# A change to a kernel

A Trainium2 kernel in raw Bass. Each change is traced through the code before it is run; then its result is given, and at the end why.

## The inputs

The reference program's inputs, by name, type and shape:

~~~text
x: float32 [1, 2048, 256]
ctx_1024: float32 [1, 1601, 256]
L0_xattn_w_q: float32 [256, 256]
L0_xattn_b_q: float32 [256]
L0_xattn_w_k: float32 [256, 256]
L0_xattn_b_k: float32 [256]
L0_xattn_w_v: float32 [256, 256]
L0_xattn_b_v: float32 [256]
L0_xattn_w_o: float32 [256, 256]
L0_xattn_b_o: float32 [256]
L0_ffn_wq: float32 [256, 256]
L0_ffn_wk: float32 [256, 256]
L0_ffn_wv: float32 [256, 256]
L0_ffn_wo: float32 [256, 256]
L0_ffn_w_router: float32 [256, 8]
L0_ffn_wg: float32 [8, 256, 704]
L0_ffn_wu: float32 [8, 256, 704]
L0_ffn_wd: float32 [8, 704, 256]
L0_ffn_g1: float32 [256]
L0_ffn_g2: float32 [256]
L1_xattn_Wq: float32 [256, 256]
L1_xattn_Wkv: float32 [256, 512]
L1_xattn_Wout: float32 [256, 256]
L1_xattn_bout: float32 [256]
L1_ffn_router_w: float32 [8, 256]
L1_ffn_router_b: float32 [8]
L1_ffn_w1: float32 [8, 256, 1024]
L1_ffn_b1: float32 [8, 1024]
L1_ffn_w2: float32 [8, 1024, 256]
L1_ffn_b2: float32 [8, 256]
L1_ffn_gamma: float32 [256]
L1_ffn_beta: float32 [256]
~~~

## The kernel

This version passes the check below. Parts that the changes do not touch are left out, as marked.

~~~python
from contextlib import ExitStack
import concourse.bass as bass
from concourse import mybir
ALU = mybir.AluOpType
ACT = mybir.ActivationFunctionType
F32 = mybir.dt.float32
BF16 = mybir.dt.bfloat16
AX_X = mybir.AxisListType.X
P = 128
S = 2048
C = 1601
D = 256
H = 16
DK = D // H
KH = D // P
NT = S // P
NC = -(-C // P)
QB = 512
NB = S // QB
SPB = QB // P
G = 4
NG = H // G
VW = 32
E = 8
# ... lines 25 to 27 left out
SCALE = DK ** -0.5
# ... lines 29 to 32 left out
PEAK_ROW = 6 * DK
SCORE_ROWS = PEAK_ROW + 3
# ... lines 35 to 40 left out
def build(nc, a, out):
    with ExitStack() as ctx:
# ... lines 43 to 51 left out
        X = sb("X", [P, NT, D])
        XN = sb("XN", [P, NT, D])
        identity = sb("identity", [P, P])
        identity16 = sb("identity16", [P, P], BF16)
        mask_qk = sb("mask_qk", [P, P], BF16)
# ... lines 57 to 63 left out
        COL = {"q0": 0, "k0": 1, "g1": 2, "g2": 3}
        ARENA = 43000
        arena = sb("arena", [P, ARENA])
        PS = ctx.enter_context(nc.psum_tensor("PS", [P, 8, QB], F32))
        def carver():
            at = [0]
            def take(*shape, dt=F32):
# ... lines 71 to 74 left out
                part = arena[:, at[0]:at[0] + words]
                at[0] += words
                assert at[0] <= ARENA, at[0]
# ... lines 78 to 81 left out
        WEIGHTS = {"q0": D, "k0": D, "v0": D, "o0": D, "q1": D, "q1_turned": D, "k1": D, "k1_turned": D, "v1": D,
                   "o1": D, "q2": D, "kv2": 2 * D, "o2": D, "router": E}
        class Weights:
            def __init__(self, take, *names):
                self.at = {name: take(KH, WEIGHTS[name]) for name in names}
                self.landed = sem("weights_landed")
            def __getitem__(self, name):
                return self.at[name]
            def sp(self, eng):
                for name, dst in self.at.items():
                    eng.dma_start(dst, a[f"w_{name}"].rearrange("(k p) n -> p k n", p=P)).then_inc(self.landed, 16)
            def wait(self, eng):
                eng.wait_ge(self.landed, 16 * len(self.at))
        q_parts = [scratch(f"q_parts{i}", (3, D, S), BF16) for i in range(3)]
        k_parts_ctx = {i: scratch(f"k_parts_ctx{i}", (3, D, C), BF16) for i in (0, 2)}
# ... lines 97 to 101 left out
        class Setup:
# ... lines 103 to 113 left out
            def act(self, eng):
                pass
            def pe(self, eng):
                pass
            def dve(self, eng):
                eng.wait_ge(self.loaded, 16 * 5)
                eng.tensor_copy(identity16[:], identity[:])
                eng.tensor_copy(mask_qk[:], self.masks[:, 0, :])
# ... lines 122 to 125 left out
        class Turn:
            def __init__(self, sources, dst, gain=None):
                self.sources, self.dst, self.gain = sources, dst, gain
                self.turned, self.copied = sem("turn_turned"), sem("turn_copied")
                self.jobs = [(b, half) for b in range(0, len(sources), SPB) for half in range(KH)]
            def pe(self, eng):
                for n, (b, half) in enumerate(self.jobs):
                    if n >= 2:
                        eng.wait_ge(self.copied, n - 1)
                    for i, (src, r) in enumerate(self.sources[b:b + SPB]):
# ... lines 136 to 138 left out
            def act(self, eng):
                for n, (b, half) in enumerate(self.jobs):
                    w = sum(r for _, r in self.sources[b:b + SPB])
                    eng.wait_ge(self.turned, n + 1)
                    scale = 1.0 if self.gain is None else self.gain[:, half:half + 1]
                    eng.activation(self.dst[:, half, b * P:b * P + w], PS[:, n % 2, 0:w], ACT.Identity,
                                   scale=scale).then_inc(self.copied, 1)
        class Project:
            def __init__(self, take, src, jobs, value_jobs, cos=None, sin=None):
                self.src, self.jobs, self.value_jobs, self.cos, self.sin = src, jobs, value_jobs, cos, sin
                self.full = take(4, QB)
                self.parts = take(4, 3, QB, dt=BF16)
                self.values = take(2 * H, VW).rearrange("p (s h) w -> p s h w", s=2)
                self.values_set = sem("project_values_set")
                self.rope = take(2, QB) if cos is not None else None
# ... lines 154 to 164 left out
                self.steps = max(len(jobs), len(value_jobs))
            def pe(self, eng):
                for n in range(self.steps):
                    if n < len(self.jobs):
                        j = self.jobs[n]
                        if n >= 3:
                            eng.wait_ge(self.full_ready, n - 2)
                        for bank, w in ((n % 3, j["w"]), (3 + n % 3, j.get("turned"))):
                            if w is None:
# ... lines 174 to 179 left out
                    if n < len(self.value_jobs):
# ... lines 181 to 184 left out
                        for k in range(KH):
                            last = eng.matmul(dst, self.src[:, k, v["c0"]:v["c0"] + r], v["w"][:, k, :],
                                              start=(k == 0), stop=(k == KH - 1 and v["bias"] is None))
                        if v["bias"] is not None:
                            last = eng.matmul(dst, ones[0:1, 0:r], v["bias"], start=False, stop=True)
                        last.then_inc(self.value_projected, 1)
            def act(self, eng):
                eng.wait_ge(self.values_set, 2)
                for n in range(max(self.steps, len(self.jobs) + 1)):
                    if n < len(self.jobs):
                        j = self.jobs[n]
# ... lines 196 to 198 left out
                        eng.activation(self.parts[:, n % 4, 0, 0:j["n"]], self.full[:, n % 4, 0:j["n"]],
                                       ACT.Copy).then_inc(self.high_ready, 1)
                    if 1 <= n <= len(self.jobs):
                        m = n - 1
                        w = self.jobs[m]["n"]
                        eng.wait_ge(self.rest_ready, m + 1)
                        eng.activation(self.parts[:, m % 4, 1, 0:w], self.full[:, m % 4, 0:w],
# ... lines 206 to 214 left out
            def dve(self, eng):
                turned = 0
                for n in range(len(self.jobs) + 2):
                    if n < len(self.jobs):
                        j = self.jobs[n]
# ... lines 220 to 223 left out
                        if j.get("turned") is not None:
# ... lines 225 to 236 left out
                        elif j.get("bias") is not None:
# ... lines 238 to 242 left out
                    if 1 <= n <= len(self.jobs):
                        m = n - 1
                        w = self.jobs[m]["n"]
                        eng.wait_ge(self.high_ready, m + 1)
                        eng.tensor_tensor(self.full[:, m % 4, 0:w], self.full[:, m % 4, 0:w],
                                          self.parts[:, m % 4, 0, 0:w], ALU.subtract).then_inc(self.rest_ready, 1)
                    if n >= 2:
                        m = n - 2
                        w = self.jobs[m]["n"]
                        eng.wait_ge(self.middle_ready, m + 1)
                        eng.tensor_tensor(self.parts[:, m % 4, 2, 0:w], self.full[:, m % 4, 0:w],
                                          self.parts[:, m % 4, 1, 0:w], ALU.subtract).then_inc(self.low_ready, 1)
# ... lines 255 to 258 left out
            def sp(self, eng):
                for n in range(self.steps):
# ... lines 261 to 267 left out
                    if n < len(self.jobs):
                        j = self.jobs[n]
                        eng.wait_ge(self.low_ready, n + 1)
                        dst = j["dst"][:, j["half"] * P:(j["half"] + 1) * P, j["c0"]:j["c0"] + j["n"]]
                        eng.dma_start(dst.rearrange("a p c -> p a c"),
                                      self.parts[:, n % 4, :, 0:j["n"]]).then_inc(self.parts_stored[n % 4], 16)
                for i in range(4):
                    eng.wait_ge(self.parts_stored[i], 16 * len(range(i, len(self.jobs), 4)))
                for i in range(2):
                    eng.wait_ge(self.value_stored[i], 16 * len(range(i, len(self.value_jobs), 2)))
        def feature_jobs(w, dst, width, scale=1.0, bias=None, turned=None):
            return [dict(w=w, turned=turned, bias=None if bias is None else bias[:, half:half + 1], scale=scale,
                         dst=dst, half=half, c0=c0, n=min(QB, width - c0))
                    for c0 in range(0, width, QB) for half in range(KH)]
        def value_jobs(w, dst, width, bias=None):
            return [dict(w=w, bias=bias, dst=dst, c0=c0, rows=min(P, width - c0)) for c0 in range(0, width, P)]
        class Context:
            def __init__(self):
# ... lines 286 to 289 left out
                self.turn = Turn([(self.rows[:, t], min(P, C - t * P)) for t in range(NC)], turned)
                self.weights = weights = Weights(take, "k0", "v0", "kv2")
                kv2 = weights["kv2"]
                self.project = Project(
                    take, turned,
                    feature_jobs(weights["k0"], k_parts_ctx[0], C, bias=cols[:, COL["k0"], :])
                    + feature_jobs(kv2[:, :, 0:D], k_parts_ctx[2], C),
                    value_jobs(weights["v0"], v_ctx[0], C, bias=rows[:, ROW["v0"], :])
                    + value_jobs(kv2[:, :, D:2 * D], v_ctx[2], C))
            def sp(self, eng):
                full = C // P
                eng.dma_start(self.rows[:, 0:full, :], a["ctx"][0:full * P, :].rearrange("(t p) d -> p t d", p=P)
                              ).then_inc(self.loaded, 16)
                eng.dma_start(self.rows[0:C - full * P, full, :], a["ctx"][full * P:C, :]).then_inc(self.loaded, 16)
                self.weights.sp(eng)
                self.project.sp(eng)
            def pe(self, eng):
                eng.wait_ge(self.loaded, 32)
                self.turn.pe(eng)
                eng.wait_ge(self.turn.copied, len(self.turn.jobs))
# ... lines 310 to 318 left out
        class Normalize:
# ... lines 320 to 331 left out
            def dve(self, eng):
                steps = 0
                if self.layer:
                    eng.tensor_reduce(stats[:, 0, :], self.x, AX_X, ALU.add).then_inc(self.step, 1)
# ... lines 336 to 339 left out
                    steps = 2
                for n in range(self.rounds):
                    is_rms = self.rms and n == self.rounds - 1
                    eng.wait_ge(self.squared, n + 1)
                    eng.tensor_reduce(stats[:, 2, :], self.squares, AX_X, ALU.add).then_inc(self.step, 1)
                    steps += 1
                    eng.wait_ge(self.step, steps)
# ... lines 347 to 351 left out
            def act(self, eng):
                for n in range(self.rounds):
                    if n == 0 and self.layer:
                        eng.wait_ge(self.centred, 1)
                    elif n:
# ... lines 357 to 362 left out
        class Prepare:
            def __init__(self, i):
# ... lines 365 to 372 left out
                self.weights = weights = Weights(take, *(("q0",), ("q1", "q1_turned", "k1", "k1_turned", "v1"),
                                                         ("q2", "kv2"))[i])
                if i == 0:
                    jobs, values_of = feature_jobs(weights["q0"], q_parts[0], S, SCALE, cols[:, COL["q0"], :]), []
                    self.project = Project(take, turned, jobs, values_of)
                elif i == 1:
                    self.tables = take(2, S)
                    self.tables_loaded = sem("prep1_tables_loaded")
                    jobs = (feature_jobs(weights["q1"], q_parts[1], S, SCALE, turned=weights["q1_turned"])
                            + feature_jobs(weights["k1"], k_parts_own[1], S, turned=weights["k1_turned"]))
                    self.project = Project(take, turned, jobs, value_jobs(weights["v1"], v_own[1], S),
                                           cos=self.tables[:, 0], sin=self.tables[:, 1])
                else:
                    jobs = (feature_jobs(weights["q2"], q_parts[2], S, SCALE)
                            + feature_jobs(weights["kv2"][:, :, 0:D], k_parts_own[2], S))
                    self.project = Project(take, turned, jobs,
                                           value_jobs(weights["kv2"][:, :, D:2 * D], v_own[2], S))
            def sp(self, eng):
                self.weights.sp(eng)
                if self.tables_loaded is not None:
                    eng.dma_start(self.tables, a["rope"].rearrange("m p s -> p m s")).then_inc(self.tables_loaded, 16)
                self.project.sp(eng)
            def pe(self, eng):
                eng.wait_ge(self.norm.done, self.norm.rounds)
                self.turn.pe(eng)
                eng.wait_ge(self.turn.copied, len(self.turn.jobs))
# ... lines 399 to 404 left out
            def dve(self, eng):
                self.norm.dve(eng)
                if self.tables_loaded is not None:
# ... lines 408 to 412 left out
        class Attention:
            BLOCKS = 2 * NB
            def __init__(self, i, has_ctx, has_own):
                self.i, self.has_ctx, self.has_own = i, has_ctx, has_own
                name = "attention"
                self.own0 = C + C % 2 if has_ctx else 0
                self.keys = self.own0 + (S if has_own else 0)
                self.nctx = NC if has_ctx else 0
                self.nv = self.nctx + (NT if has_own else 0)
                take = carver()
                self.k = [take(G, self.keys, dt=BF16) for _ in range(2)]
                self.v = [take(self.nv, G, VW) for _ in range(2)]
                self.q = [take(G, QB, dt=BF16) for _ in range(NB)]
                self.probs = [[take(2, QB) for _ in range(2)] for _ in range(2)]
                self.sums = [take(QB) for _ in range(2)]
                self.attended = XN[:] if i != 1 else take(NT, D)
                self.peaks = take(SPB * G, 8)
                self.peak = take(3, SPB * G)
                self.peak_parts = take(P // (SPB * G), SPB * G, dt=BF16)
                self.peak_rows = take(P, dt=BF16)
                self.inverse = take(SPB, G)
                self.kv_landed = [sem(f"{name}_kv_landed{i}") for i in range(2)]
                self.q_landed = [sem(f"{name}_q_landed{i}") for i in range(NB)]
                self.ones_set = sem(f"{name}_ones_set")
                self.ring_ready = sem(f"{name}_ring_ready")
                self.ring_read = sem(f"{name}_ring_read")
                self.peaks_split = sem(f"{name}_peaks_split")
                self.peaks_copied = sem(f"{name}_peaks_copied")
                self.peaks_landed = sem(f"{name}_peaks_landed")
                self.scores_ready = sem(f"{name}_scores_ready")
                self.probs_ready = sem(f"{name}_probs_ready")
                self.probs_used = sem(f"{name}_probs_used")
                self.sums_copied = sem(f"{name}_sums_copied")
# ... lines 446 to 483 stand in the diff
                        yield what, n, x, start
                        start += 1
                    else:
                        yield what, n, x, None
            def ring_bank(self, r):
# ... lines 489 to 516 stand in the diff
                    for t in range(SPB * (b + 1)):
                        units.append((self.own0 + t * P, P, self.nctx + t, max(0, t - SPB * b) * P, t >= SPB * b))
                return units
            def before(self, n, of):
                return sum(len(of[m % NB]) for m in range(n))
            def attended_count(self, it, n):
                return it * self.units_loop + self.before(n + 1, self.units) + 2
# ... lines 524 to 530 stand in the diff
                            kv = 16 * self.kv_loads
# ... lines 532 to 539 stand in the diff
                    last.then_inc(self.ring_ready, 1)
                def turn_peaks(it, n, r):
                    eng.wait_ge(self.peaks_split, it * self.BLOCKS + n + 1)
                    eng.wait_ge(self.ring_read, it * self.ring_loop + r + 1)
                    eng.transpose(PS[:, self.ring_bank(r), :].bitcast(BF16)[:, 0:P],
                                  self.peak_parts[:, :, :].rearrange("p a b -> p (a b)"),
                                  identity16[:]).then_inc(self.ring_ready, 1)
                def scores(it, n, u, pair):
                    b, par = n % NB, n // NB
                    count = self.before(n, self.units) + u
                    k0, r, _, q0, masked = self.units[b][u]
                    if u == 0 and pair == 0:
                        eng.wait_ge(self.peaks_landed, it * (16 * self.BLOCKS) + 16 * (n + 1))
                    eng.wait_ge(self.probs_ready, it * (2 * self.units_loop) + 2 * count + pair + 1)
                    for h in range(2):
                        j = 2 * pair + h
                        last = eng.matmul(PS[0:r, j, q0:QB], self.k[par][0:SCORE_ROWS, j, k0:k0 + r],
                                          self.q[b][0:SCORE_ROWS, j, q0:QB], start=True, stop=not masked)
                        if masked:
                            last = eng.matmul(PS[:, j, q0:q0 + P], identity16[:], mask_kq[:], start=False, stop=True)
                    last.then_inc(self.scores_ready, 1)
                def attend(it, n, u):
                    b, par = n % NB, n // NB
                    count = self.before(n, self.units) + u
                    _, r, t, q0, _ = self.units[b][u]
                    eng.wait_ge(self.probs_ready, it * (2 * self.units_loop) + 2 * count + 4)
                    if u == 0:
                        eng.wait_ge(self.sums_copied, it * self.BLOCKS + n + 1)
                    for j in range(G):
                        last = eng.matmul(PS[VW * j:VW * (j + 1), 6, q0:QB], self.v[par][0:r, t, j, :],
                                          self.probs[count % 2][j // 2][0:r, j % 2, q0:QB],
                                          start=(u == 0), stop=(u == len(self.units[b]) - 1))
                    last.then_inc(self.probs_used, 1)
                def turn_sums(it, n, r):
                    eng.wait_ge(self.sums_copied, it * self.BLOCKS + n + 2)
                    eng.wait_ge(self.ring_read, it * self.ring_loop + r + 1)
                    for s in range(SPB):
                        last = eng.transpose(PS[:, self.ring_bank(r), s * P:(s + 1) * P],
                                             self.sums[n % 2][:, s * P:(s + 1) * P], identity[:])
                    last.then_inc(self.ring_ready, 1)
                def do(it, steps, start):
                    for what, n, x, r in self.walk(steps, start):
                        if what == "piece":
                            piece(it, n, x, r)
                        elif what == "peaks":
                            turn_peaks(it, n, r)
                        elif what == "sums":
                            turn_sums(it, n, r)
                        elif what == "scores":
                            scores(it, n, *x)
                        else:
                            attend(it, n, x)
                eng.sem_inc(self.probs_used, 2)
                eng.wait_ge(self.ones_set, 2)
                do(0, self.first, 0)
                with eng.Fori(0, NG // 2) as it:
                    do(it, self.steps, self.ring_first)
            def act(self, eng):
                eng.sem_inc(self.probs_ready, 2)
                with eng.Fori(0, NG // 2) as it:
                    count = 0
                    for n in range(self.BLOCKS):
                        for _, r, _, q0, _ in self.units[n % NB]:
                            eng.wait_ge(self.probs_used, it * self.units_loop + count + 1)
                            for pair in range(2):
                                eng.wait_ge(self.scores_ready, it * (2 * self.units_loop) + 2 * count + pair + 1)
                                eng.activation(self.probs[count % 2][pair][0:r, :, q0:QB],
                                               PS[0:r, 2 * pair:2 * pair + 2, q0:QB], ACT.Exp
                                               ).then_inc(self.probs_ready, 1)
                            count += 1
            def dve(self, eng):
                LINKS = 5 * self.BLOCKS
                links = [0]
                def link(it, ins):
                    links[0] += 1
# ... lines 615 to 626 stand in the diff
                    for s in range(SPB):
                        last = eng.tensor_reduce(self.peak[:, 0, :].rearrange("p (j s) -> p j s", j=G)[:, :, s],
                                                 self.peaks[:, G * s:G * (s + 1), 0:self.banks(n % NB, s)], AX_X,
                                                 ALU.max, negate=True)
                    link(it, last)
                    link(it, eng.tensor_copy(self.peak_parts[:, 0, :], self.peak[:, 0, :]))
                    link(it, eng.tensor_tensor(self.peak[:, 1, :], self.peak[:, 0, :], self.peak_parts[:, 0, :],
                                               ALU.subtract))
                    link(it, eng.tensor_copy(self.peak_parts[:, 1, :], self.peak[:, 1, :]))
                    eng.tensor_tensor(self.peak_parts[:, 2, :], self.peak[:, 1, :], self.peak_parts[:, 1, :],
                                      ALU.subtract).then_inc(self.peaks_split, 1)
                def copy_peaks(it, n, r):
                    eng.wait_ge(self.ring_ready, it * self.ring_loop + r + 1)
                    if n:
                        eng.wait_ge(self.peaks_landed, it * (16 * self.BLOCKS) + 16 * n)
                    rows48 = 3 * SPB * G
                    eng.tensor_copy(self.peak_rows[0:rows48, :],
                                    PS[0:rows48, self.ring_bank(r), :].bitcast(BF16)[:, 0:P]
                                    ).then_inc(self.peaks_copied, 1)
                    eng.wait_ge(self.peaks_copied, it * self.BLOCKS + n + 1)
                    eng.sem_inc(self.ring_read, 1)
                def copy_sums(it, n):
                    eng.wait_ge(self.probs_used, self.attended_count(it, n))
                    eng.tensor_copy(self.sums[n % 2], PS[:, 6, :]).then_inc(self.sums_copied, 1)
                def divide(it, n, r):
                    b, group = n % NB, n // NB
                    eng.wait_ge(self.ring_ready, it * self.ring_loop + r + 1)
                    turned = PS[:, self.ring_bank(r), :].rearrange("p (s j d) -> p s j d", s=SPB, j=G)
                    link(it, eng.reciprocal(self.inverse, turned[:, :, :, DK]))
                    dst = self.attended[:, SPB * b:SPB * (b + 1), bass.ds(it * (2 * G * DK) + group * (G * DK), G * DK)]
                    eng.tensor_tensor(dst.rearrange("p s (j d) -> p s j d", j=G), turned[:, :, :, 0:DK],
                                      self.inverse.unsqueeze(3).to_broadcast([P, SPB, G, DK]),
                                      ALU.mult).then_inc(self.ring_read, 1)
                def do(it, steps, start):
                    for what, n, x, r in self.walk(steps, start):
                        if what == "piece":
                            piece(it, n, x, r)
                            if x == len(self.pieces[n % NB]) - 1:
                                split_peaks(it, n, r)
                        elif what == "peaks":
                            copy_peaks(it, n, r)
                        elif what == "sums":
                            divide(it, n, r)
                        elif what == "attend" and x == len(self.units[n % NB]) - 1:
                            copy_sums(it, n)
                eng.sem_inc(self.ring_read, 3)
                eng.sem_inc(self.sums_copied, 1)
                link(0, eng.memset(self.peak_parts, 0.0))
                for par in range(2):
                    eng.memset(self.k[par][PEAK_ROW:SCORE_ROWS, :, :], 1.0).then_inc(self.ones_set, 1)
                do(0, self.first, 0)
                before = links[0]
                with eng.Fori(0, NG // 2) as it:
                    do(it, self.steps, self.ring_first)
                assert links[0] - before == LINKS, links[0]
            def pool(self, eng):
                pass
            @property
            def kv_loads(self):
                return (6 + 2) * self.has_ctx + (6 + 1) * self.has_own
            def sp(self, eng):
                i, GD = self.i, G * DK
                def load_group(par, group):
                    done, n = self.kv_landed[par], 0
                    for own, src, c0, w in ((False, k_parts_ctx.get(i), 0, C), (True, k_parts_own.get(i), self.own0, S)):
                        if not (self.has_own if own else self.has_ctx):
                            continue
                        for slot, part in enumerate(K_PARTS):
                            eng.dma_start(self.k[par][slot * DK:(slot + 1) * DK, :, c0:c0 + w],
                                          src[part, bass.ds(group * GD, GD), :].rearrange("(j d) c -> d j c", d=DK)
                                          ).then_inc(done, 16)
                            n += 1
                    cols_of = bass.ds(group * (G * VW), G * VW)
                    if self.has_ctx:
                        full = C // P
                        eng.dma_start(self.v[par][:, 0:full].rearrange("p t j w -> p t (j w)"),
                                      v_ctx[i][0:full * P, cols_of].rearrange("(t p) w -> p t w", p=P)).then_inc(done, 16)
                        eng.dma_start(self.v[par][0:C - full * P, full].rearrange("p j w -> p (j w)"),
                                      v_ctx[i][full * P:C, cols_of]).then_inc(done, 16)
                        n += 2
                    if self.has_own:
                        eng.dma_start(self.v[par][:, self.nctx:self.nv].rearrange("p t j w -> p t (j w)"),
                                      v_own[i][:, cols_of].rearrange("(t p) w -> p t w", p=P)).then_inc(done, 16)
                        n += 1
                    assert n == self.kv_loads, (n, self.kv_loads)
                def load_queries(b, group):
                    for slot, part in enumerate(Q_PARTS):
                        eng.dma_start(self.q[b][slot * DK:(slot + 1) * DK, :, :],
                                      q_parts[i][part, bass.ds(group * GD, GD), b * QB:(b + 1) * QB]
                                      .rearrange("(j d) c -> d j c", d=DK)).then_inc(self.q_landed[b], 16)
                def store_peaks(it, n):
                    eng.wait_ge(self.peaks_copied, it * self.BLOCKS + n + 1)
                    b = n % NB
                    eng.dma_start(self.q[b][PEAK_ROW:SCORE_ROWS].rearrange("p j (s c) -> p (j s) c", s=SPB),
                                  self.peak_rows[0:3 * SPB * G, :]).then_inc(self.peaks_landed, 16)
                load_queries(0, 0)
                load_group(0, 0)
# ... lines 724 to 744 stand in the diff
                take = carver()
                if i == 1:
                    take(ARENA - KH * S - KH * D)
                self.turned = take(KH, S)
                self.weights = Weights(take, f"o{i}")
                self.w = self.weights[f"o{i}"]
                self.turn = Turn([(attended[:, t], P) for t in range(NT)], self.turned)
                self.projected, self.added = sem("out_projected"), sem("out_added")
            def pe(self, eng):
                self.turn.pe(eng)
                eng.wait_ge(self.turn.copied, len(self.turn.jobs))
                self.weights.wait(eng)
                for n in range(NT // 2):
                    if n >= 4:
                        eng.wait_ge(self.added, n - 3)
                    for h in range(2):
                        t, dst = 2 * n + h, PS[:, 2 + n % 4, h * D:(h + 1) * D]
                        for k in range(KH):
                            last = eng.matmul(dst, self.turned[:, k, t * P:(t + 1) * P], self.w[:, k, :],
                                              start=(k == 0), stop=(k == KH - 1 and self.bias is None))
                        if self.bias is not None:
# ... lines 766 to 777 left out
            def pool(self, eng):
                pass
        class Experts:
            FT = -(-F0 // P)
            FC = F0 // 2
            BLOCKS = 2 * S // P + E - 1
            K = BLOCKS + 1
            def __init__(self):
# ... lines 786 to 790 left out
                def reuse(n):
                    used[0] += n
                    assert used[0] <= NT * D
                    return normed[:, used[0] - n:used[0]]
                self.x_in = [reuse(D) for _ in range(2)]
                self.x_turned = [dims(reuse(KH * P), KH, P) for _ in range(2)]
                self.silu = [reuse(self.FC) for _ in range(2)]
                self.hidden = [reuse(F0) for _ in range(2)]
                self.hidden_turned = [take(self.FT, P) for _ in range(2)]
                self.y = [take(D) for _ in range(2)]
                self.weights = Weights(take, "router")
                self.share = [take(NT) for _ in range(2)]
# ... lines 803 to 808 left out
                at = [0]
                def part(n):
                    at[0] += n
                    assert at[0] <= NT * D
                    return words[:, at[0] - n:at[0]]
                self.grid = [part(E * NT * NT) for _ in range(1)][0]
                self.by_expert = [part(NT * E) for _ in range(9)]
                self.few = [part(E) for _ in range(5)]
                self.row = [part(NT) for _ in range(2)]
# ... lines 818 to 847 left out
            def sp(self, eng):
# ... lines 849 to 855 left out
                for e in range(E):
                    for g, src in enumerate((a["wg"], a["wu"])):
                        at = (e * 2 + g) * KH
                        eng.dma_start(self.gate_up[:, at:at + KH, :],
# ... lines 860 to 877 left out
                with eng.Fori(0, (self.BLOCKS - 1) // 2) as it:
# ... lines 879 to 883 left out
                store(self.BLOCKS - 1, (self.BLOCKS - 1) % 2)
            def pool(self, eng):
# ... lines 886 to 893 left out
                for par in range(2):
                    eng.wait_ge(self.y_stored[par], 16 * (1 + len(range(par, self.BLOCKS, 2))))
# ... lines 896 to 902 left out
            def pe(self, eng):
# ... lines 904 to 906 left out
                eng.wait_ge(self.turn.copied, len(self.turn.jobs))
# ... lines 908 to 923 left out
                def turn_x(k, par, first=0):
                    eng.wait_ge(self.x_landed[par], first)
# ... lines 926 to 965 left out
                with eng.Fori(0, (self.BLOCKS - 1) // 2) as it:
# ... lines 967 to 974 left out
                k = self.BLOCKS - 1
                turn_hidden(k, k % 2)
                mix(k, k % 2, expert_of(k))
            def act(self, eng):
# ... lines 979 to 1001 left out
                with eng.Fori(0, (self.BLOCKS - 1) // 2) as it:
# ... lines 1003 to 1007 left out
                copy_hidden(self.BLOCKS - 1, (self.BLOCKS - 1) % 2)
            def dve(self, eng):
# ... lines 1010 to 1023 left out
                shifted, powers, probs, rank, chosen, share, first, second, place = [
# ... lines 1025 to 1027 left out
                at = 0
                consts = []
                for n in (E * E, NT * NT, NT, self.K):
                    consts.append(self.constants[:, at:at + n])
                    at += n
# ... lines 1033 to 1038 left out
                link(eng.tensor_reduce(total, logits, AX_X, ALU.max))
                eng.tensor_tensor(shifted, logits, over_experts(total), ALU.subtract).then_inc(self.shifted, 1)
                eng.wait_ge(self.route_exp, 1)
                link(eng.tensor_reduce(other_total, powers, AX_X, ALU.add))
# ... lines 1043 to 1055 left out
                link(eng.tensor_reduce(rank, better, AX_X, ALU.add))
# ... lines 1057 to 1059 left out
                link(eng.tensor_reduce(other_total, share, AX_X, ALU.add))
# ... lines 1061 to 1063 left out
                link(eng.tensor_reduce(rank, better, AX_X, ALU.add))
                link(eng.tensor_scalar(rank, rank, 0.5, None, ALU.is_lt))
                link(eng.tensor_tensor(first, rank, chosen, ALU.mult))
                link(eng.tensor_tensor(second, chosen, first, ALU.subtract))
# ... lines 1068 to 1070 left out
                link(eng.tensor_reduce(rows_in, counts, AX_X, ALU.add))
# ... lines 1072 to 1074 left out
                link(eng.tensor_reduce(shifted.rearrange("p t e -> p e t"), tiles, AX_X, ALU.add))
# ... lines 1076 to 1078 left out
                link(eng.tensor_reduce(blocks_in, filled, AX_X, ALU.add))
                before = self.grid[:, 0:E * E].rearrange("p (e o) -> p e o", e=E)
                link(eng.tensor_tensor(before, blocks_in.unsqueeze(1).to_broadcast([P, E, E]), earlier, ALU.mult))
                link(eng.tensor_reduce(block_start, before, AX_X, ALU.add))
# ... lines 1083 to 1087 left out
                link(eng.tensor_reduce(number, ended, AX_X, ALU.add))
# ... lines 1089 to 1092 left out
                for c, which in enumerate((first, second)):
                    link(eng.tensor_tensor(powers, which, share, ALU.mult))
                    link(eng.tensor_reduce(self.share[c], powers, AX_X, ALU.add))
                    link(eng.tensor_tensor(powers, which, place, ALU.mult))
                    link(eng.tensor_reduce(total, powers, AX_X, ALU.add))
# ... lines 1098 to 1121 left out
                with eng.Fori(0, (self.BLOCKS - 1) // 2) as it:
# ... lines 1123 to 1128 left out
                copy_y(self.BLOCKS - 1, (self.BLOCKS - 1) % 2, 16 * (1 + (self.BLOCKS - 1) // 2))
# ... lines 1130 to 1137 left out
        class FeedForward:
            FT = F1 // P
            PER_PASS = 2 * FT
            def __init__(self):
# ... lines 1142 to 1149 left out
                self.hidden = [take(self.FT, QB) for _ in range(2)]
# ... lines 1151 to 1174 left out
            def pe(self, eng):
                eng.wait_ge(self.norm.done, 1)
                self.turn.pe(eng)
                eng.wait_ge(self.turn.copied, len(self.turn.jobs))
# ... lines 1179 to 1191 left out
                with eng.Fori(0, NB // 2) as it:
                    for x in range(2):
                        for f in range(self.FT):
                            count = x * self.FT + f
                            eng.wait_ge(self.activated, it * self.PER_PASS + count + 1)
                            for k in range(KH):
                                last = eng.matmul(PS[:, count % 4, :], self.w1[:, k, f * P:(f + 1) * P],
                                                  self.turned[:, k, bass.ds(it * (2 * QB) + x * QB, QB)],
# ... lines 1200 to 1219 left out
            def dve(self, eng):
# ... lines 1221 to 1230 left out
                eng.wait_ge(self.added, 2 + 2 * NB)
# ... lines 1232 to 1253 left out
        for stage in stages:
            with nc.Block() as block:
                @block.sync
                def _(eng):
                    stage.sp(eng)
                @block.scalar
                def _(eng):
                    stage.act(eng)
                @block.tensor
                def _(eng):
                    stage.pe(eng)
                @block.vector
                def _(eng):
                    stage.dve(eng)
                @block.gpsimd
                def _(eng):
                    stage.pool(eng)
            nc.all_engine_barrier(sems_to_clear=stage_semaphores)
def kernel(**inputs):
# ... lines 1273 to 1278 left out
    def column(v):
# ... lines 1280 to 1314 left out
~~~

## The check

Each version is built for the chip and then run in the instruction-level simulator with its race detector on. The run must end, and the outputs must be finite and agree with the reference within bounds. A version can fail by a data race, a semaphore race, a deadlock, NaN or inf, wrong values, a read of memory that it has not written, or a refusal by the build. The simulator fills memory that was never written with NaN and refuses most reads of bytes that still belong to an earlier tile. The race detector takes semaphore waits and drains, with what follows from them, as order. Queue order serves between TensorE's matmuls and transposes, except in the row-tile case below; on another engine it does not order a compute instruction's write after an earlier compute instruction's read, whatever the distance. It also counts as data races, when nothing orders them, two engines on one PSUM bank and 32-partition quadrant, reads included; two matmuls from different row tiles of one tiling mode into one bank and quadrant; and two Pool instructions in which different Q7 cores both read or both write the same 16 partitions, the cores being counted from each operand's start partition. A wait on an engine's compute instruction covers its earlier compute instructions. Most reads of SBUF or PSUM bytes last written under another tensor's name are refused, padding included.

## Change 1, to the kernel above

~~~diff
--- before.py
+++ after.py
@@ -446,38 +446,91 @@
                 self.chain = sem(f"{name}_chain")
                 self.plan()
             RING = (4, 5, 7)
+            LOOK = 3
             def plan(self):
                 self.pieces = [self.pieces_of(b) for b in range(NB)]
                 self.units = [self.units_of(b) for b in range(NB)]
                 while (2 * sum(map(len, self.pieces)) + 2 * self.BLOCKS) % len(self.RING):
-                    self.pieces[0].append(min(self.pieces[0], key=lambda x: sum(w for _, _, w, _ in x[3])))
+                    self.pieces[0].append(min(self.pieces[0], key=self.width))
                 self.units_loop = 2 * sum(map(len, self.units))
                 assert self.units_loop % 2 == 0
-                self.first = [("piece", 0, k) for k in range(len(self.pieces[0]))] + [("peaks", 0, 0)]
-                self.steps, last = [], None
-                for n in range(self.BLOCKS):
-                    nu, np = len(self.units[n % NB]), len(self.pieces[(n + 1) % NB])
-                    until, k = 4 * max(nu - 3, 1), 0
-                    for u in range(nu):
-                        for spot in range(4):
-                            if spot < 2:
-                                self.steps.append(("scores", n, (u, spot)))
-                            elif spot == 2 and last is not None:
-                                self.steps.append(("attend", *last))
-                            while k < np and k * until < (4 * u + spot + 1) * np:
-                                self.steps.append(("piece", n + 1, k))
-                                k += 1
-                        if n and u == 1:
-                            self.steps.append(("sums", n - 1, 0))
-                        if u == max(nu - 2, 1):
-                            assert k == np
-                            self.steps.append(("peaks", n + 1, 0))
-                        last = (n, u)
-                self.steps += [("attend", *last), ("sums", self.BLOCKS - 1, 0)]
+                jobs = [(what, n, k) for n in range(2 * self.BLOCKS)
+                        for what, k in [("piece", k) for k in range(len(self.pieces[n % NB]))] + [("peaks", 0)]]
+                a_pass = sum(n < self.BLOCKS for _, n, _ in jobs)
+                least = len(self.pieces[0]) + 1
+                most = sum(len(self.pieces[n]) + 1 for n in range(self.LOOK))
+                _, lead = min((self.lay_out(jobs, lead, a_pass)[0], lead) for lead in range(least, most))
+                _, self.first, self.steps = self.lay_out(jobs, lead, a_pass)
                 in_ring = ("piece", "peaks", "sums")
                 self.ring_first = len(self.first)
                 self.ring_loop = sum(x[0] in in_ring for x in self.steps)
                 assert self.ring_loop % len(self.RING) == 0
+            def lay_out(self, jobs, lead, a_pass):
+                column, fixed, word = 1 / 2.4, 66, 1.04
+                tensor = vector = 0.0
+                read = [0.0] * len(self.RING)
+                steps, at = [], 0
+                def job(what, n, k):
+                    nonlocal tensor, vector
+                    steps.append((what, n, k))
+                    tensor = max(tensor, read[-len(self.RING)])
+                    if what == "piece":
+                        width = self.width(self.pieces[n % NB][k])
+                        tensor += column * width
+                        vector = max(vector, tensor + 100) + fixed + word * width
+                        if k == len(self.pieces[n % NB]) - 1:
+                            vector += 1000
+                    elif what == "peaks":
+                        tensor = max(tensor, vector if steps[-2][:2] == ("piece", n) else tensor) + 60
+                        vector = max(vector, tensor + 100) + 300
+                    else:
+                        tensor += 900
+                        vector = max(vector, tensor + 100) + 400
+                    read.append(vector)
+                def next_jobs(block, forced):
+                    nonlocal at
+                    while at < lead + a_pass:
+                        what, n, k = jobs[at]
+                        if not (forced and n <= block):
+                            if n > block + self.LOOK - 1 or read[-len(self.RING)] > tensor:
+                                return
+                            if what == "peaks" and vector > tensor + 1200:
+                                return
+                        job(what, n, k)
+                        at += 1
+                while at < lead:
+                    job(*jobs[at])
+                    at += 1
+                first, last = len(steps), None
+                start = tensor
+                for n in range(self.BLOCKS):
+                    nu = len(self.units[n % NB])
+                    for u in range(nu):
+                        q0 = self.units[n % NB][u][3]
+                        if u == 0:
+                            next_jobs(n, True)
+                        for spot in range(3):
+                            if spot < 2:
+                                steps.append(("scores", n, (u, spot)))
+                                tensor += 2 * column * (QB - q0)
+                            elif last is not None:
+                                steps.append(("attend", *last))
+                                tensor += 4 * column * (QB - q0)
+                                if u == 0:
+                                    vector = max(vector, tensor) + fixed + word * QB
+                            if u == 1 and spot == 2:
+                                job("sums", n - 1, 0) if n else None
+                            next_jobs(n + 1 if u >= nu - 2 else n, u >= nu - 2 and spot == 1)
+                        last = (n, u)
+                steps += [("attend", *last), ("sums", self.BLOCKS - 1, 0)]
+                while at < lead + a_pass:
+                    job(*jobs[at])
+                    at += 1
+                time = start + (NG // 2) * (max(tensor, vector) - start)
+                return time, steps[:first], steps[first:]
+            @staticmethod
+            def width(piece):
+                return sum(w for _, _, _, w, _ in piece[4])
             def walk(self, steps, start):
                 for what, n, x in steps:
                     if what in ("piece", "peaks", "sums"):
@@ -489,28 +542,32 @@
                 return self.RING[r % len(self.RING)]
             def pieces_of(self, b):
                 found = []
-                for j in range(G):
-                    for s in range(SPB):
-                        runs = [(0, C, None)] if self.has_ctx else []
-                        if self.has_own:
-                            own = (SPB * b + s) * P
-                            if own:
-                                runs.append((self.own0, own, None))
-                            runs.append((self.own0 + own, P, 0))
-                        banks, at = [[]], 0
-                        for k0, n, m in runs:
-                            while n:
-                                if at == QB:
-                                    banks.append([])
-                                    at = 0
-                                w = min(n, QB - at)
-                                banks[-1].append((at, k0, w, m))
-                                at, k0, n = at + w, k0 + w, n - w
-                                m = None if m is None else m + w
-                        found += [(j, s, c, parts) for c, parts in enumerate(banks)]
+                for s in range(SPB):
+                    runs = [(0, C, None)] if self.has_ctx else []
+                    if self.has_own:
+                        own = (SPB * b + s) * P
+                        if own:
+                            runs.append((self.own0, own, None))
+                        runs.append((self.own0 + own, P, 0))
+                    banks, at = [[]], 0
+                    for k0, n, m in runs:
+                        while n:
+                            if at == QB:
+                                banks.append([])
+                                at = 0
+                            w = min(n, QB - at)
+                            banks[-1].append((at, k0, w, m))
+                            at, k0, n = at + w, k0 + w, n - w
+                            m = None if m is None else m + w
+                    for c, parts in enumerate(banks):
+                        heads = min(QB // at, G) if c == len(banks) - 1 else 1
+                        for j in range(0, G, heads):
+                            heads = min(heads, G - j)
+                            found.append((j, heads, s, c, [(j + h, h * at + x, k0, w, m)
+                                                           for h in range(heads) for x, k0, w, m in parts]))
                 return found
             def banks(self, b, s):
-                return 1 + max(c for _, t, c, _ in self.pieces[b] if t == s)
+                return 1 + max(c for _, _, t, c, _ in self.pieces[b] if t == s)
             def units_of(self, b):
                 units = [(t * P, min(P, C - t * P), t, 0, False) for t in range(self.nctx)]
                 if self.has_own:
@@ -524,7 +581,7 @@
             def pe(self, eng):
                 def piece(it, n, k, r):
                     b, par = n % NB, n // NB % 2
-                    j, s, _, parts = self.pieces[b][k]
+                    _, _, s, _, parts = self.pieces[b][k]
                     if k == 0:
                         eng.wait_ge(self.q_landed[b], it * (2 * 96) + 96 * (n // NB + 1))
                         if b == 0:
@@ -532,8 +589,8 @@
                             eng.wait_ge(self.kv_landed[par], it * kv + kv * (1 + n // self.BLOCKS))
                     eng.wait_ge(self.ring_read, it * self.ring_loop + r + 1)
                     todo = [(at, w, self.q[b][0:PEAK_ROW, j, s * P:(s + 1) * P],
-                             self.k[par][0:PEAK_ROW, j, k0:k0 + w]) for at, k0, w, _ in parts]
-                    todo += [(at, w, identity16[:], mask_qk[:, m:m + w]) for at, _, w, m in parts if m is not None]
+                             self.k[par][0:PEAK_ROW, j, k0:k0 + w]) for j, at, k0, w, _ in parts]
+                    todo += [(at, w, identity16[:], mask_qk[:, m:m + w]) for _, at, _, w, m in parts if m is not None]
                     for x, (at, w, lhs, rhs) in enumerate(todo):
                         last = eng.matmul(PS[:, self.ring_bank(r), at:at + w], lhs, rhs, start=(x == 0),
                                           stop=(x == len(todo) - 1))
@@ -615,12 +672,13 @@
                     ins.then_inc(self.chain, 1)
                     eng.wait_ge(self.chain, it * LINKS + links[0])
                 def piece(it, n, k, r):
-                    j, s, c, parts = self.pieces[n % NB][k]
-                    width = parts[-1][0] + parts[-1][2]
+                    j, heads, s, c, parts = self.pieces[n % NB][k]
+                    width = self.width(self.pieces[n % NB][k])
                     eng.wait_ge(self.ring_ready, it * self.ring_loop + r + 1)
                     if self.pieces[n % NB].index(self.pieces[n % NB][k]) < k:
                         eng.wait_ge(self.ring_read, it * self.ring_loop + r + 3)
-                    eng.tensor_reduce(self.peaks[:, G * s + j, c:c + 1], PS[:, self.ring_bank(r), 0:width], AX_X,
+                    eng.tensor_reduce(self.peaks[:, G * s + j:G * s + j + heads, c],
+                                      PS[:, self.ring_bank(r), 0:width].rearrange("p (j k) -> p j k", j=heads), AX_X,
                                       ALU.max).then_inc(self.ring_read, 1)
                 def split_peaks(it, n, r):
                     eng.wait_ge(self.ring_read, it * self.ring_loop + r + 4)
@@ -724,21 +782,26 @@
                 for b in range(1, NB):
                     load_queries(b, 0)
                 load_group(1, 1)
-                store_peaks(0, 0)
+                for what, n, _ in self.first:
+                    if what == "peaks":
+                        store_peaks(0, n)
                 with eng.Fori(0, NG // 2) as it:
-                    for n in range(self.BLOCKS):
-                        b, second = n % NB, n // NB
-                        store_peaks(it, n + 1)
-                        eng.wait_ge(self.probs_used, self.attended_count(it, n))
-                        load_queries(b, it * 2 + 1 if not second else it * (-2) + 2)
-                        if b == NB - 1:
-                            load_group(second, it * (-2) + 2 + second)
+                    for what, n, x in self.steps:
+                        if what == "peaks":
+                            store_peaks(it, n)
+                        elif what == "attend" and x == len(self.units[n % NB]) - 1:
+                            b, second = n % NB, n // NB
+                            eng.wait_ge(self.probs_used, self.attended_count(it, n))
+                            load_queries(b, it * 2 + 1 if not second else it * (-2) + 2)
+                            if b == NB - 1:
+                                load_group(second, it * (-2) + 2 + second)
                 loops = NG // 2
                 for b in range(NB):
                     eng.wait_ge(self.q_landed[b], 96 * (1 + 2 * loops))
                 for par in range(2):
                     eng.wait_ge(self.kv_landed[par], 16 * self.kv_loads * (1 + loops))
-                eng.wait_ge(self.peaks_landed, 16 * (1 + loops * self.BLOCKS))
+                early = sum(what == "peaks" for what, _, _ in self.first)
+                eng.wait_ge(self.peaks_landed, 16 * (early + loops * self.BLOCKS))
         class Output:
             def __init__(self, i, attended, residual, dst, bias):
                 self.bias, self.residual, self.dst = bias, residual, dst
~~~

### Trace

1. Hunks in order.
 - `plan`: replaces the fixed step list with `jobs`, `lead` and `lay_out`. Touches `self.first`, `self.steps`, `ring_first`, `ring_loop`.
 - `lay_out`, `width`: a build-time model that places ring jobs up to `LOOK = 3` blocks ahead.
 - `pieces_of`, `banks`: `s` becomes the outer loop; the short last bank is packed with several heads. Pieces become 5-tuples.
 - PE `piece`: takes the head from `parts`. Ring banks 4, 5, 7.
 - DVE `piece`: one `tensor_reduce` writes `heads` columns of `self.peaks`.
 - SP: follows `self.first` and `self.steps` for `store_peaks`, `load_queries`, `load_group`; the final `peaks_landed` count uses `early`.

2. Python and tuple shapes. Pieces are `(j, heads, s, c, [(j + h, h * at + x, k0, w, m)])`. `width` sums the fourth field of `piece[4]`, which is `w`. PE unpacks `_, _, s, _, parts`; DVE unpacks five names; `banks` takes fields three and four. `steps[-2]` in the peaks branch always exists, since a piece precedes any peaks job. `jobs` has 2·`a_pass` entries and `lead` stays under three blocks' worth, so `jobs[at]` is in range. The names close.

3. Packing by hand. With context only, C = 1601 = 3·512 + 65. For each `s`, three full banks give 12 single-head pieces. The last has `at` = 65, `heads` = min(7, 4) = 4 and width 260, so a block holds 4·13 = 52 pieces. With own keys only and b = 0, s = 0: `at` = 128, four heads, 512 columns; s = 1: 256, two heads; s = 2: 384, one head. If `heads` is 3, `range(0, 4, 3)` gives j = 0 with 3 heads and j = 3 with min(3, 1) = 1. Every head appears once and no piece passes 512 columns, one bank.

4. Does `start=(x == 0)` break packed heads? The first matmul clears the written bits of the bank over the quadrants it writes. All outputs have 128 partitions, so all four are cleared. The PSUM page of the Trainium skill says a later matmul without the flag overwrites where the bit is clear. Head 1 at columns 65..129 therefore overwrites. Mask matmuls come after all score matmuls in `todo`, at each head's own `at`, and add. Columns 0 to width−1 are all written before the read, and no second group opens in that bank.

5. The new reduce. Input `PS[:, bank, 0:width]` viewed as [P, heads, at] divides exactly, because every head has the same parts. Output `self.peaks[:, G*s+j : G*s+j+heads, c]` is [P, heads], fp32 in SBUF with step 8; PSUM is the only tensor input. Banks reach 8 at most with both key sets (1601 + 2048 = 3649 columns), fitting `peaks` `[.., 8]`. `split_peaks` reads `0:banks` for each s, all written: legal and covered.

6. Reuse of `peaks` on DVE, where queue order is not enough. `split_peaks` waits `ring_read` at r + 4, which with the initial 3 means read r is complete. The next block's reduces overwrite `peaks` only after `link(it, last)` has waited on the last of the four reading reduces. The padding duplicate in `pieces[0]` waits r + 3, covering every earlier reduce. `peak_parts` is rewritten by split n+1 only after `copy_peaks(n)` waited `ring_ready` for the transpose, and job order keeps peaks n ahead of n+1's pieces.

7. Ring counts. A pass holds `a_pass` = 2·sum(pieces) + 8 jobs plus 8 sums, the quantity that the `while` makes divisible by 3. For i = 0: 2·208 + 16 = 432, so no padding. PE waits `ring_read` ≥ r + 1, meaning job r − 3 is read; bank r % 3 is then free. Across `it` the offset is `ring_loop`, a multiple of 3. `LINKS` = 40: the window `lead .. lead + a_pass` contains eight last pieces (4 links each) and eight divides. The assertion subtracts `before`, so extra splits in `first` do no harm.

8. How far ahead, and is `q` overwritten too early? In block m the last attend of m − 1 is issued at u = 0, spot 2. Block argument m allows n up to m + 2, where slot (m + 2) % 4 belonged to m − 2, already attended. Only for u ≥ nu − 2 is m + 3 allowed; nu is at least 4, so u ≥ 2, after attend(m − 1). On SP, `wait_ge(self.probs_used, attended_count)` for m − 1 stands earlier than `store_peaks(m + 3)`, so the scores that read rows 96..98 are complete. `load_queries` touches rows 0..95 only.

9. Query and key waits. Take piece n = 10 in it = 0, first possible late in m = 7: b = 2, wait 96·(2 + 1) = 288. Loads for b = 2 are the first 96, after attend 2, and after attend 6: 288. Piece n = 8 waits `kv_landed[0]` ≥ 2·kv, met by the load after attend 3. Piece 4 in it = 1 waits 2·kv on par 1, met by the load after attend 7 of it = 0. Could that load hit keys still being read? Pieces 4..7 and their scores precede attend 7 on PE, and the wait covers them.

10. Is there a cycle? PE, DVE and SP all walk the same list, and every wait points to an earlier or equal entry: scores(n) needs peaks n, which `next_jobs(n, True)` forces before u = 0. `turn_sums` follows the last attend of its block; `copy_sums` sits at that attend. ACT needs attend u − 2, issued before scores u. `copy_peaks(n)` waits for store n − 1, earlier on SP, which is held only by earlier peak copies and earlier attends. No cycle remains.

11. `peaks_landed`: can store n + 1 fill the count for scores n? Copy n + 1 waits 16·(n + 1) first, and store n + 1 waits on that copy, so only one such DMA is in flight. The skipped wait under `if n` is only for n = 0, always in `first`, since `lead` ≥ `least`. The end wait is 16·(early + 2·8), matching `early` stores plus 8 per loop.

12. Last trip. In it = 1 the trailing jobs read dummy reloads (`it * (-2) + 2` = 0), all landed and finite; the ring drains because DVE walks the same tail. SP's final waits cover every DMA.

13. Weighing. No step leaves an open fault. The riskiest new access is `store_peaks` up to three blocks ahead into `q[b]`, closed by the earlier `attended_count` wait on SP at the same list's "attend". Next is the packed bank, closed by `start=(x == 0)` over all quadrants. Lines left out around `sb` and semaphore setup are unaffected. The forecast is a pass.

Verdict before the run: it passes the check (chance of passing: 87 in 100).

### Result

The version passed the check.

## Why change 1 passed

A near version failed with a semaphore race:

~~~text
SemaphoreRace: Pool (I-15110) drains, which waits for semaphore $138 attention_peaks_landed to reach 560, the software DGE's count for the DMAs it queued on it, but the semaphore is at 288 after being decremented or cleared without a dma_reset: on hardware Pool is still waiting (dma_reset the semaphore before clearing it).
~~~

From that version to this one:

~~~diff
--- before.py
+++ after.py
@@ -739,18 +739,5 @@
                 assert links[0] - before == LINKS, links[0]
             def pool(self, eng):
-                def store_peaks(it, n):
-                    eng.wait_ge(self.peaks_copied, it * self.BLOCKS + n + 1)
-                    b = n % NB
-                    eng.dma_start(self.q[b][PEAK_ROW:SCORE_ROWS].rearrange("p j (s c) -> p (j s) c", s=SPB),
-                                  self.peak_rows[0:3 * SPB * G, :]).then_inc(self.peaks_landed, 16)
-                def do(it, steps):
-                    for what, n, _ in steps:
-                        if what == "peaks":
-                            store_peaks(it, n)
-                do(0, self.first)
-                with eng.Fori(0, NG // 2) as it:
-                    do(it, self.steps)
-                early = sum(what == "peaks" for what, _, _ in self.first)
-                eng.wait_ge(self.peaks_landed, 16 * (early + NG // 2 * self.BLOCKS))
+                pass
             @property
             def kv_loads(self):
@@ -786,4 +773,9 @@
                                       q_parts[i][part, bass.ds(group * GD, GD), b * QB:(b + 1) * QB]
                                       .rearrange("(j d) c -> d j c", d=DK)).then_inc(self.q_landed[b], 16)
+                def store_peaks(it, n):
+                    eng.wait_ge(self.peaks_copied, it * self.BLOCKS + n + 1)
+                    b = n % NB
+                    eng.dma_start(self.q[b][PEAK_ROW:SCORE_ROWS].rearrange("p j (s c) -> p (j s) c", s=SPB),
+                                  self.peak_rows[0:3 * SPB * G, :]).then_inc(self.peaks_landed, 16)
                 load_queries(0, 0)
                 load_group(0, 0)
@@ -791,11 +783,17 @@
                     load_queries(b, 0)
                 load_group(1, 1)
+                for what, n, _ in self.first:
+                    if what == "peaks":
+                        store_peaks(0, n)
                 with eng.Fori(0, NG // 2) as it:
-                    for n in range(self.BLOCKS):
-                        b, second = n % NB, n // NB
-                        eng.wait_ge(self.probs_used, self.attended_count(it, n))
-                        load_queries(b, it * 2 + 1 if not second else it * (-2) + 2)
-                        if b == NB - 1:
-                            load_group(second, it * (-2) + 2 + second)
+                    for what, n, x in self.steps:
+                        if what == "peaks":
+                            store_peaks(it, n)
+                        elif what == "attend" and x == len(self.units[n % NB]) - 1:
+                            b, second = n % NB, n // NB
+                            eng.wait_ge(self.probs_used, self.attended_count(it, n))
+                            load_queries(b, it * 2 + 1 if not second else it * (-2) + 2)
+                            if b == NB - 1:
+                                load_group(second, it * (-2) + 2 + second)
                 loops = NG // 2
                 for b in range(NB):
@@ -803,4 +801,6 @@
                 for par in range(2):
                     eng.wait_ge(self.kv_landed[par], 16 * self.kv_loads * (1 + loops))
+                early = sum(what == "peaks" for what, _, _ in self.first)
+                eng.wait_ge(self.peaks_landed, 16 * (early + loops * self.BLOCKS))
         class Output:
             def __init__(self, i, attended, residual, dst, bias):
~~~

The change keeps `store_peaks` on SP although it reorders its calls: `for what, n, _ in self.first:` and the walk over `self.steps` both run in `def sp`, while `pool` stays `pass`.

The near version put the same function and both loops in `pool`, so the software DGE kept its own count of DMAs queued on `attention_peaks_landed`. The message says Pool's drain waits for 560 while the semaphore stands at 288 after being decremented or cleared without a dma_reset. Likely the clear is `sems_to_clear=stage_semaphores` after an attention stage and a later stage uses the semaphore again. The numbers fit: each stage adds 16·(early + 16), so early = 1 gives 272, early = 2 gives 288, and together 560. The values of early are not printed.

The near version's end wait does not help: it covers the current stage, and the count survives the clear. The rule that a Pool DMA semaphore needs a dma_reset before it is cleared, if a later stage's Pool DMAs use it again, comes from the message. The DMA page supports the split: DMAs from Pool are software-generated and those from SP are not.

The reordering also holds. A peak row for block m + 3 reuses the slot of m − 1, and SP meets `eng.wait_ge(self.probs_used, self.attended_count(it, n))` for m − 1 earlier in the same list.

The trace in hindsight. Steps 8, 10 and 11 decided the case: slot reuse behind the attend wait, one list order for PE, DVE and SP, and one peak store in flight. Recounted, they hold: 52 pieces per block and 432 ring jobs for context only, 40 links, 288 for piece 10, and a last wait of 16·(early + 16). The trace never asked what the issuing queue means for a semaphore cleared between stages, which is the near version's fault; it merely placed the stores on SP. Step 13 set the left-out semaphore setup aside by assumption. The pass settles, for the simulator, the packed banks and the extended look-ahead; a chip run was not run.

To carry over. When a DMA moves between SP and Pool in a kernel whose semaphores are cleared between stages, check whether its completion semaphore is cleared and used again without a dma_reset, besides checking that the end wait counts every DMA.
